# A change to a kernel

A Trainium2 kernel in raw Bass. Each change is traced through the code before it is run; then its result is given, and at the end why.

## The inputs

From the reference program:

~~~python
kernel_name = 'mk_conv_seq_d4_conv_nhwc256_r2_e030a0'
~~~

The reference program's inputs, by name, type and shape:

~~~text
x: float32 [4, 64, 128, 128]
L0_conv_w1: float32 [16, 64]
L0_conv_bn1_gamma: float32 [16]
L0_conv_bn1_beta: float32 [16]
L0_conv_bn1_mean: float32 [16]
L0_conv_bn1_var: float32 [16]
L0_conv_x_min: float32 [16, 4]
L0_conv_x_max: float32 [16, 4]
L0_conv_y_min: float32 [16, 4]
L0_conv_y_max: float32 [16, 4]
L0_conv_bn2_gamma: float32 [64]
L0_conv_bn2_beta: float32 [64]
L0_conv_bn2_mean: float32 [64]
L0_conv_bn2_var: float32 [64]
L1_conv_ln1_w: float32 [4, 64]
L1_conv_ln1_b: float32 [4, 64]
L1_conv_ln2_w: float32 [4, 64]
L1_conv_ln2_b: float32 [4, 64]
L1_conv_w1: float32 [4, 2, 64, 64]
L1_conv_w2: float32 [4, 2, 64, 64]
L1_conv_b1: float32 [4, 2, 64]
L1_conv_b2: float32 [4, 2, 64]
L1_conv_mlp_w1: float32 [4, 64, 256]
L1_conv_mlp_b1: float32 [4, 256]
L1_conv_mlp_w2: float32 [4, 256, 64]
L1_conv_mlp_b2: float32 [4, 64]
L2_conv_w1: float32 [16, 64]
L2_conv_bn1_gamma: float32 [16]
L2_conv_bn1_beta: float32 [16]
L2_conv_bn1_mean: float32 [16]
L2_conv_bn1_var: float32 [16]
L2_conv_x_min: float32 [16, 4]
L2_conv_x_max: float32 [16, 4]
L2_conv_y_min: float32 [16, 4]
L2_conv_y_max: float32 [16, 4]
L2_conv_bn2_gamma: float32 [64]
L2_conv_bn2_beta: float32 [64]
L2_conv_bn2_mean: float32 [64]
L2_conv_bn2_var: float32 [64]
L3_conv_w1: float32 [16, 64]
L3_conv_bn1_gamma: float32 [16]
L3_conv_bn1_beta: float32 [16]
L3_conv_bn1_mean: float32 [16]
L3_conv_bn1_var: float32 [16]
L3_conv_x_min: float32 [16, 4]
L3_conv_x_max: float32 [16, 4]
L3_conv_y_min: float32 [16, 4]
L3_conv_y_max: float32 [16, 4]
L3_conv_bn2_gamma: float32 [64]
L3_conv_bn2_beta: float32 [64]
L3_conv_bn2_mean: float32 [64]
L3_conv_bn2_var: float32 [64]
~~~

## The kernel

This version passes the check below. Parts that the changes do not touch are left out, as marked.

~~~python
from contextlib import ExitStack
import numpy as np
import concourse.bass as bass
from concourse import mybir
F32 = mybir.dt.float32
F16 = mybir.dt.float16
I32 = mybir.dt.int32
ALU = mybir.AluOpType
ACT = mybir.ActivationFunctionType
AX = mybir.AxisListType
P = 128
B, C = 4, 64
NB = 4
K = C // NB
HALF = P // 2
L = 4
HID = 256
HC = HID // P
KW = P // 2 + 1
THR = 0.01
BANK = 512
UNITS = 4 * B
RING = 8
U_ROWS = HALF // 4
U_CHUNKS = U_ROWS * P // BANK
BN1_EPS, BN2_EPS, LN_EPS = 1e-5, 1e-3, 1e-5
(DELTA_Z, DELTA, IDENT, DFT_W, DFT_H, DFT_HI, IDFT_E, IDFT_O, SYM_E, SYM_O, CENTRE,
# ... lines 28 to 33 stand in the diff
    out[DELTA] = n[None, :] - n[:, None]
    out[DELTA_Z] = n[None, :] - z_rows()[:, None]
    out[IDENT] = np.eye(P)
# ... lines 37 to 44 stand in the diff
    real[0], real[HALF] = 1 / P, np.cos(turn[HALF]) / P
    imag = -2 * np.sin(turn[1:HALF]) / P
    out[IDFT_E][:KW], out[IDFT_E][KW:] = real, imag
# ... lines 48 to 53 stand in the diff
    return out.astype(np.float32)
def chain(eng, sem, count, ins):
    count[0] += 1
    ins.then_inc(sem, 1)
    eng.wait_ge(sem, count[0])
def clear(nc, sems):
    nums = sorted(s.num for s in sems)
    starts = [n for n in nums if n - 1 not in nums]
    for a in starts:
        b = a
        while b in nums:
            b += 1
        nc.gpsimd.sem_clear(range(a, b))
def box_layer(nc, layer, const, w, turns, src, dst, zd, s_par, s_z_out):
    tag = f"box{layer}"
    par_before, z_before = 16 * layer * N_PAR, layer * 16 * UNITS // 4
    with ExitStack() as ctx:
        def sb(name, shape):
            return ctx.enter_context(nc.sbuf_tensor(f"{tag}_{name}", shape, F32))
        def psum(name):
            return ctx.enter_context(nc.psum_tensor(f"{tag}_{name}", [P, BANK], F32))
        def sem(name):
            return ctx.enter_context(nc.semaphore(f"{tag}_{name}"))
        banks = [psum(f"bank{i}") for i in range(8)]
# ... lines 78 to 130 left out
        with nc.Block() as block:
# ... lines 132 to 172 left out
            def _(pool):
# ... lines 174 to 181 left out
                def store_unit(t):
                    b, part = divmod(t, UNITS // B)
                    pool.wait_ge((s_z_dve, s_z_act)[t % 2], t // 2 + 1)
                    to = zd[b].rearrange("k (t j r) q -> t j k (r q)", t=UNITS // B, j=2 * U_CHUNKS)[part]
                    pool.dma_start(to, zs[:, t % 4, :]).then_inc(s_z_out[t % 4], 16)
                def make_raw(i, u):
                    if not is_first_group(i):
                        pool.wait_ge(s_taps, i * 3 + u - 2)
                    for axis in range(2):
                        e = edges[:, axis, :, bass.ds((i * 3 + u) * NB, NB)]
                        d = delta[:, axis, None, None, :].broadcast_to([P, 2, NB, P])
                        ins = nc.gpsimd.tensor_tensor(raw[:, u, 2 * axis:2 * axis + 2], d,
                                                      e[:, :, :, None].broadcast_to([P, 2, NB, P]), ALU.add)
# ... lines 195 to 210 left out
            def _(dve):
                n = [0]
                V = nc.vector
                def make_taps(i, u, part):
                    k = i * 3 + u
                    r = raw[:, u].rearrange("p (a m) n i -> p a m (n i)", a=2)
                    if part == 0:
                        dve.wait_ge(s_raw, k + 1)
                        V.tensor_scalar(raw[:, u], raw[:, u], 0.0, 1.0, ALU.max, ALU.min).then_inc(s_clip, 1)
                    elif part == 1:
# ... lines 221 to 224 left out
                        V.tensor_tensor(taps[:, u].rearrange("p a n i -> p a (n i)"), r[:, :, 0], r[:, :, 1],
                                        ALU.subtract).then_inc(s_taps, 1)
# ... lines 227 to 230 left out
                V.tensor_reduce(w1_half[:], ident[0:2 * K, 0:2 * K].rearrange("p (h k) -> p h k", h=2), AX.X, ALU.add)
                dve.wait_ge(s_bn1_turn, 1)
                chain(dve, s_step, n, V.tensor_copy(bn1c[:], banks[0][:, 0:4]))
                V.tensor_scalar(inv1c[:], bn1c[:, 0:1], BN1_EPS, None, ALU.add).then_inc(s_var, 1)
# ... lines 235 to 243 left out
                V.tensor_tensor(bias1[:, 1:2], bn1c[:, 3:4], bias1[:, 0:1], ALU.subtract).then_inc(s_bias1, 1)
                dve.wait_ge(s_w1_turn, 1)
                V.tensor_copy(w1bd[:], banks[0][:, 4:4 + 2 * K]).then_inc(s_w1, 1)
                def second_bn():
                    dve.wait_ge(s_par, par_before + 16 * N_PAR)
                    V.tensor_scalar(t2[:, 0, :], bn2[:, 3, :], BN2_EPS, None, ALU.add).then_inc(s_var, 1)
# ... lines 250 to 253 left out
                    V.tensor_tensor(t2[:, 1, :], edges[:, 0, 0, :], edges[:, 0, 1, :], ALU.subtract)
                    chain(dve, s_step, n, V.tensor_tensor(t2[:, 2, :], edges[:, 1, 0, :], edges[:, 1, 1, :],
                                                          ALU.subtract))
                    V.tensor_tensor(bias2, bn2[:, 1, :], bias2, ALU.subtract)
# ... lines 258 to 262 left out
                for t in range(0, UNITS, 2):
# ... lines 264 to 266 left out
                    V.tensor_scalar(zs[:, t % 4, :], banks[z_banks[t % 4]][:], bias1[:, 1:2], None, ALU.add
# ... lines 268 to 278 left out
                def group(i):
                    for l in range(steps(i)):
# ... lines 281 to 286 left out
                        V.tensor_tensor(summed[:, l % 2], pre[:, l % 2], res, ALU.add).then_inc(s_sum, 1)
# ... lines 288 to 292 left out
            def _(act):
# ... lines 294 to 320 left out
                def group(i):
                    for l in range(steps(i)):
# ... lines 323 to 326 left out
                        nc.scalar.activation(half1[:, l % 2], banks[l % 2].rearrange("p (n i) -> p n i", n=NB),
                                             ACT.Copy).then_inc(s_h1, 1)
# ... lines 329 to 335 left out
            def _(pe):
# ... lines 337 to 342 left out
                for t in range(UNITS):
# ... lines 344 to 346 left out
                    for j in range(U_CHUNKS):
                        mm = nc.tensor.matmul(banks[z_banks[t % 4]][j * 2 * K:(j + 1) * 2 * K, :], w1bd[:],
                                              xc[:, t % RING, j * BANK:(j + 1) * BANK], start=True, stop=True)
                    mm.then_inc(s_z_mm, 1)
# ... lines 351 to 363 left out
                def second(i, l):
# ... lines 365 to 374 left out
                    for j in range(NB):
                        h, t = half1[:, l % 2, j, :], taps[:, u, 1, j, :]
                        mm = nc.tensor.matmul(banks[2 + l % 3][:, j * P:(j + 1) * P], t if turns else h,
                                              h if turns else t, start=True, stop=True)
                    mm.then_inc(s_f2, 1)
# ... lines 380 to 391 left out
def box_rows(nc, layer, const, w, src, dst, zd, table, kept, s_early, s_early_par, s_last, s_par, s_z_out):
# ... lines 393 to 395 left out
    with ExitStack() as ctx:
# ... lines 397 to 400 left out
        def sem(name):
            return ctx.enter_context(nc.semaphore(f"{tag}_{name}"))
        banks = [psum(f"bank{i}") for i in range(8)]
# ... lines 404 to 425 left out
        s_turn, s_rows_dve, s_rows_act = sem("turn"), sem("rows_dve"), sem("rows_act")
# ... lines 427 to 434 left out
        def four(a):
            return a.rearrange("p (n i) -> p n i", n=4)
        def reverse(a):
            return four(a)[:, :, ::-1]
        with nc.Block() as block:
            @block.sync
            def _(sp):
                for t in range(UNITS // 2, UNITS):
# ... lines 443 to 445 left out
                    hs = slice((3 - g) * P // 4, (4 - g) * P // 4)
# ... lines 447 to 474 left out
            def _(pool):
# ... lines 476 to 483 left out
                def store_unit(t):
                    b, g = divmod(t, UNITS // B)
                    pool.wait_ge((s_z_dve, s_z_act)[t % 2], t // 2 + 1)
                    to = zd[b].rearrange("(g r j) k q -> g (j k) r q", g=UNITS // B, j=8)[g]
                    pool.dma_start(to, four(zs[:, t % 4])).then_inc(s_z_out[t % 4], 16)
# ... lines 489 to 495 left out
            def _(dve):
                n = [0]
                V = nc.vector
                V.tensor_reduce(w1_half[:], ident[0:2 * K, 0:2 * K].rearrange("p (h k) -> p h k", h=2), AX.X, ALU.add)
                dve.wait_ge(s_early_par, 16 * (2 + 4 * P // K))
                V.tensor_scalar(inv1c[:], bn1c[:, 0:1], BN1_EPS, None, ALU.add).then_inc(s_var, 1)
# ... lines 502 to 509 left out
                V.tensor_tensor(bias1[:, 1:2], bn1c[:, 3:4], bias1[:, 0:1], ALU.subtract).then_inc(s_bias1, 1)
                dve.wait_ge(s_w1_turn, 1)
                V.tensor_copy(w1bd[:], banks[0][:, 4:4 + 2 * K]).then_inc(s_w1, 1)
                def make_table():
                    dve.wait_ge(s_par, par_before + 16 * N_PAR)
                    V.tensor_scalar(t2[:, 0, :], bn2[:, 3, :], BN2_EPS, None, ALU.add).then_inc(s_var, 1)
                    dve.wait_ge(s_ends, 16 * 4)
                    for m in range(2):
                        ins = V.tensor_scalar(ramps[:, m], line[:], ends[:, m:m + 1], None, ALU.add)
# ... lines 519 to 522 left out
                    V.tensor_tensor(ramps[:, 0], ramps[:, 0], ramps[:, 1], ALU.subtract).then_inc(s_table, 1)
                def second_bn():
# ... lines 525 to 528 left out
                    V.tensor_tensor(t2[:, 1, :], edges[:, 0, 0, :], edges[:, 0, 1, :], ALU.subtract)
                    chain(dve, s_step, n, V.tensor_tensor(t2[:, 2, :], edges[:, 1, 0, :], edges[:, 1, 1, :],
                                                          ALU.subtract))
                    V.tensor_tensor(bias2, bn2[:, 1, :], bias2, ALU.subtract)
# ... lines 533 to 535 left out
                def z_out(t):
# ... lines 537 to 539 left out
                    V.tensor_scalar(zs[:, t % 4], banks[z_banks[t % 2]][:], bias1[:, 1:2], None, ALU.add
# ... lines 541 to 543 left out
                for t in range(UNITS + 1):
                    if t < UNITS:
                        for j in (1, 3):
# ... lines 547 to 549 left out
                            V.tensor_copy(reverse(rows[:, t % 2, j]), four(banks[turn_banks[j]])).then_inc(s_rows_dve, 1)
# ... lines 551 to 559 left out
                for s in range(STEPS):
# ... lines 561 to 563 left out
                    V.tensor_tensor(summed[:, s % 2], pre[:, s % 2], x[:, :, :, s].rearrange("p b h -> p (b h)"), ALU.add
# ... lines 565 to 567 left out
            def _(act):
# ... lines 569 to 583 left out
                for t in range(UNITS + 1):
                    if t < UNITS:
                        for j in (0, 2):
# ... lines 587 to 589 left out
                            nc.scalar.activation(reverse(rows[:, t % 2, j]), four(banks[turn_banks[j]]), ACT.Copy
# ... lines 591 to 596 left out
                def first_out(f):
# ... lines 598 to 604 left out
                    nc.scalar.activation(half1[:, k % 2, :, b], four(banks[f % 2]), ACT.Copy).then_inc(s_h1, 1)
# ... lines 606 to 619 left out
            def _(pe):
                for t in range(UNITS + 1):
# ... lines 622 to 625 left out
                    if t < UNITS:
# ... lines 627 to 631 left out
                        for j in range(4):
                            if t >= 1:
                                pe.wait_ge((s_rows_act, s_rows_dve)[j % 2], 2 * t - 1 + j // 2)
                            for r in range(4):
                                h = P - 2 - 32 * g - 8 * r - 2 * j
                                mm = nc.tensor.transpose(banks[turn_banks[j]][:, r * P:(r + 1) * P],
                                                         x[:, b, h:h + 2].rearrange("p h c -> p (h c)"), ident[:])
                            mm.then_inc(s_turn, 1)
                    u = t - 1
                    if u >= 0:
# ... lines 642 to 647 left out
                        for j in range(4):
                            mm = nc.tensor.matmul(banks[z_banks[u % 2]][j * 2 * K:(j + 1) * 2 * K, :], w1bd[:],
                                                  rows[:, u % 2, j], start=True, stop=True)
                        mm.then_inc(s_z_mm, 1)
# ... lines 652 to 684 left out
N_PAR = 4 + 4 + 2
N_CHUNK = 17
GROUPS = C // 4
HB = 8
BLOCKS = P // HB
SH = 2 * HB
LOADS = 4
INVERSES = HALF // HB
SETS = 4
RUNS = B * L
N_WLOAD = 26
RSQRT_GUESS = 0x5F3759DF
CUBIC = 3.0 / 8.0
ROOT_STEPS = 11
def image_of(n):
    return n // 8 * 2 + n % 2
def layer_of(n):
    return n // 2 % L
def fresh(n):
    return n < 0 or layer_of(n) == L - 1
def fresh_count(n):
# ... lines 706 to 712 stand in the diff
CLOSED = (0, 1, 7, 8, 9, 11)
NEXT_SLOTS = (48, 49, 51, 53)
def parts_before(slot):
    if slot <= FORWARD_SLOT:
        return sum(slot > s for s in REST_SLOTS)
    if slot <= SPECTRUM_SLOT:
        return U_FORWARD + 4 * (slot - FORWARD_SLOT)
# ... lines 720 to 726 stand in the diff
def chunk(i):
    return 1 if i == 0 else 4
def first_kw(i):
    return HALF if i == 0 else 4 * (i - 1)
def strip_row(k, u):
    return 112 - SH * k if u else SH * k
def block_row(q):
    return strip_row(q // 4, q // 2 % 2) + q % 2 * HB
def strip_pieces(k, u):
    if not u:
        return [(0, SH * k, SH)]
    return [(0, 113 - SH * k, SH)] if k else [(0, 113, SH - 1), (SH - 1, HALF, 1)]
def has_second(number):
    return 0 <= number < SETS * RUNS
def has_first(number):
    return 0 <= number < SETS * RUNS
FIRST_ROOT, END_ROOT = -7, SETS * RUNS - 1
def strips_of(r):
    if (r + 1) % SETS:
        order = ((1, 0, 3), (2, 0, 2), (1, 1, 1), (2, 1, 0))
    else:
# ... lines 748 to 758 left out
def root_step(nc, dve, step, n, view, j):
    V = nc.vector
# ... lines 761 to 763 left out
    if j == 0:
        ins = V.scalar_tensor_tensor(out=v, in0=total, scalar=-1.0 / (C * C), in1=total, op0=ALU.mult, op1=ALU.mult)
    elif j == 1:
        ins = V.scalar_tensor_tensor(out=v, in0=total_sq, scalar=1.0 / C, in1=v, op0=ALU.mult, op1=ALU.add)
    elif j == 2:
        ins = V.tensor_scalar(v, v, 0.0, LN_EPS, ALU.max, ALU.add)
    elif j == 3:
        ins = V.tensor_scalar(r.bitcast(I32), v.bitcast(I32), -0.5, float(RSQRT_GUESS), ALU.mult, ALU.add)
    elif j in (4, 8):
        ins = V.tensor_tensor(total, r, r, ALU.mult)
    elif j == 5:
        ins = V.tensor_tensor(total, total, v, ALU.mult)
    elif j == 6:
        ins = V.scalar_tensor_tensor(out=total, in0=total, scalar=-10.0 / 3.0, in1=total, op0=ALU.add, op1=ALU.mult)
    elif j == 7:
        ins = V.scalar_tensor_tensor(out=r, in0=total, scalar=5.0, in1=r, op0=ALU.add, op1=ALU.mult)
    elif j == 9:
        ins = V.scalar_tensor_tensor(out=total, in0=total, scalar=-0.5 * CUBIC ** 3, in1=v, op0=ALU.mult, op1=ALU.mult)
    else:
        ins = V.scalar_tensor_tensor(out=r, in0=total, scalar=1.5 * CUBIC, in1=r, op0=ALU.add, op1=ALU.mult)
    n[0] += 1
    return ins.then_inc(step, 1)
def afno_layers(nc, const, w, src, dst, kept, early, s_early, s_early_par, s_last):
    with ExitStack() as ctx:
        def sb(name, shape, dtype=F32):
            return ctx.enter_context(nc.sbuf_tensor(f"a_{name}", shape, dtype))
        def sem(name):
            s = ctx.enter_context(nc.semaphore(f"a_{name}"))
            sems.append(s)
            return s
        def psum(name, cols=BANK):
            return ctx.enter_context(nc.psum_tensor(f"a_{name}", [P, cols], F32))
        sems = []
        wide = psum("wide", 2 * BANK)
        turned, result = psum("turned"), psum("result")
        bank = [psum(f"bank{i}") for i in range(4)]
        images = kept["images"]
        x = images[:, B - 1].rearrange("p (h c) -> p h c", c=C)
        y = [images[:, i].rearrange("p (c q) -> p c q", q=P) for i in range(2)]
        taken = [0]
        def third(cols):
            a = taken[0]
            taken[0] += cols
# ... lines 807 to 813 stand in the diff
        sq = sb("sq", [P, SH, C])
        odd = sb("odd", [P, HB, C])
        upper = sb("upper", [P, C, SH])
        stage = sb("stage", [P, 2, SH, C])
        xf = sb("xf", [P, BANK])
        o1 = sb("o1", [P, BANK])
        o2 = sb("o2", [P, 3, 4, 2, C])
        mag = sb("mag", [P, 2, 4, 2, C])
        ends = sb("ends", [P, 2, 2, C])
        stat = sb("stat", [P, 4, SETS, 2, 2 * SH])
        ident = kept["ident"]
        dft_w = kept["dft_w"]
        dft_h, dft_hi, idft_e, idft_o, sym_e, sym_o = (
            sb(n, [P, P]) for n in ("dft_h", "dft_hi", "idft_e", "idft_o", "sym_e", "sym_o"))
        mix1_fold, mix2 = sb("mix1_fold", [P, L, P]), sb("mix2", [P, L, P])
        mix1_b, mix1_b0 = sb("mix1_b", [P, L]), sb("mix1_b0", [P, L])
        mix2_b = sb("mix2_b", [P, L, 2 * C])
        up_fold, up_b, up_b2 = third(L * HID).rearrange("p (l q) -> p l q", l=L), sb("up_b", [P, L, HC]), sb("up_b2", [P, L, HC])
        down, down_b = third(L * HC * C).rearrange("p (l j c) -> p l j c", l=L, j=HC), sb("down_b", [P, L])
        ln1, ln2 = sb("ln1", [P, L, 2]), sb("ln2", [P, L, 2])
        room = hidden[:].rearrange("p r j q -> p (r j q)")
        mix1, mix1_s = (room[:, i * L * P:(i + 1) * L * P].rearrange("p (l q) -> p l q", l=L) for i in range(2))
        up, up_s = (room[:, (2 + 2 * i) * L * P:(4 + 2 * i) * L * P].rearrange("p (l q) -> p l q", l=L) for i in range(2))
        centre = room[:, 6 * L * P:6 * L * P + P]
        s_const, s_wscaled, s_wfold, s_wready = (sem(n) for n in ("const", "wscaled", "wfold", "wready"))
        s_w = sem("w")
        s_raw = [sem(f"raw{i}") for i in range(2)]
        s_spill, s_reload = [sem(f"spill{i}") for i in range(8)], [sem(f"reload{i}") for i in range(8)]
        s_stage_out = [sem(f"stage_out{i}") for i in range(2)]
        s_stage = sem("stage")
        s_step, s_act_step = sem("step"), sem("act_step")
        s_sq, s_sq_read, s_root, s_y, s_fold = (sem(n) for n in ("sq", "sq_read", "root", "y", "fold"))
# ... lines 846 to 852 stand in the diff
        def four(a):
            return a.rearrange("p (a b) -> p a b", a=4)
        def rows(a):
            return a.rearrange("p (h c) -> p h c", c=C)
        def squares_of(r, kind, u):
# ... lines 858 to 863 stand in the diff
            return 16 * (n + 1) * len(strip_pieces(k, u))
        def staged(k, u, n):
            i = stored_count(n)
            return 16 * (SETS * i + k + 1 + (i + 1 if u else 0))
        def strip_of(n, k, u):
            row = strip_row(k, u)
            return stage[:, u] if fresh(n) and n > -2 else x[:, row:row + SH]
        def copy_spectrum(i, copy, negate, eng, step, count):
            ps, cs = four(bank[i % 4]), slice(4 * i, 4 * i + 4)
            re, im = ps[:, :, 0:KW].rearrange("p c k -> p k c"), ps[:, :, KW:P].rearrange("p c k -> p k c")
            copy(g[HALF:P, 1:KW - 1, 0, cs], im[HALF:P])
            chain(eng, step, count, negate(g[HALF:P, :, 1, cs], re[HALF:P]))
            copy(g[0:HALF + 1, :, 0, cs], re[0:HALF + 1])
            return copy(g[0:HALF + 1, 1:KW - 1, 1, cs], im[0:HALF + 1])
        def periods():
            for n in range(-2, RUNS + 1):
                for q in range(BLOCKS if n < RUNS else 2):
                    yield n, q
        def parts(n, q, s, inverse, forward, spectrum, backward):
            for u in parts_in(q, s):
                if u < U_FORWARD:
                    if 0 <= n < RUNS:
                        inverse(n, INVERSES // 2 + u)
                elif 0 <= n + 1 < RUNS:
                    if u < U_SPECTRUM:
                        forward(n + 1, u - U_FORWARD)
                    elif u < U_BACKWARD:
                        spectrum(n + 1, u - U_SPECTRUM)
                    elif u < U_NEXT:
                        backward(n + 1, u - U_BACKWARD)
                    else:
                        inverse(n + 1, u - U_NEXT)
        with nc.Block() as block:
            @block.sync
            def _(sp):
                def load_raw(n):
                    if n >= 0:
                        sp.wait_ge(s_iw, INVERSES * n + 1)
                    for i in range(LOADS):
                        cs = slice(i * C // LOADS, (i + 1) * C // LOADS)
                        sp.dma_start(y[n % 2][:, cs, :], src[image_of(n + 2)][:, cs, :]).then_inc(s_raw[n % 2], 16)
# ... lines 905 to 925 left out
                for t, i in ((ident, IDENT), (dft_w, DFT_W), (dft_h, DFT_H), (dft_hi, DFT_HI), (idft_e, IDFT_E),
# ... lines 927 to 929 left out
                for n, q in periods():
                    if (n, q) == (RUNS - 1, 4):
                        sp.wait_ge(s_iw, INVERSES * n + 1)
                        with nc.allow_non_contiguous_dma("small parameters"):
                            for to, what in early:
                                sp.dma_start(to, what).then_inc(s_early_par, 16)
# ... lines 936 to 961 left out
            def _(pool):
# ... lines 963 to 988 left out
                def inverse(n, j):
                    pool.wait_ge(s_odd, INVERSES * n + j + 1)
                    pool.wait_ge(s_even, INVERSES * n + j + 1)
                    lo, m = 120 - HB * j, HB if j else HB - 1
                    if j == 0:
                        G.tensor_tensor(x[:, P - 1:P], x[:, P - 1:P], odd[:, HB - 1:HB], ALU.add)
                    if j in POOL_ODD:
                        G.tensor_tensor(x[:, HB * j:HB * j + HB], x[:, HB * j:HB * j + HB], odd[:, ::-1], ALU.add)
                    G.tensor_tensor(x[:, lo:lo + m], x[:, lo:lo + m], odd[:, 0:m], ALU.subtract).then_inc(s_x_up, 1)
# ... lines 998 to 1008 left out
                def next_y(n, k, u):
# ... lines 1010 to 1016 left out
                    to = upper[:] if u else y[n % 2][:, :, SH * k:SH * k + SH]
                    G.tensor_tensor(to, strip_of(n, k, u).rearrange("p h c -> p c h"), std.broadcast_to([P, C, SH]),
                                    ALU.mult).then_inc(s_y, 1)
                def fold(n, k, half):
                    number, m = SETS * (n + 2) + k, SH if k else SH - 1
                    yn, here = y[n % 2], slice(113 - SH * k, 113 - SH * k + m)
                    mirrored = slice(P - here.start, P - here.stop, -1)
                    if half == 0:
                        pool.wait_ge(s_y, 2 * number + 2)
                        if k == 0:
                            G.tensor_copy(yn[:, :, HALF:HALF + 1], upper[:, :, SH - 1:SH])
                        G.tensor_tensor(yn[:, :, here], yn[:, :, mirrored], upper[:, :, 0:m], ALU.subtract)
                    else:
                        G.tensor_tensor(yn[:, :, mirrored], yn[:, :, mirrored], upper[:, :, 0:m], ALU.add
# ... lines 1031 to 1035 left out
                def masked(n, j):
                    before, mask = N_CHUNK * n, mask_of(j)
                    kw, lo = first_kw(j), 1 if j < 2 else 0
                    pool.wait_ge(s_top, 2 * (before + j + 1))
                    if j < 2:
                        ins = G.tensor_tensor(ends[:, 1 - j], o2[:, j % 3, 0], mask[:, 0:1].broadcast_to([P, 2, C]), ALU.mult)
                    if j > 0:
                        for r in range(2):
                            to = slice(r * HALF + kw + lo, r * HALF + kw + 4)
                            ins = G.tensor_tensor(y[n % 2][:, :, to].rearrange("p c k -> p k c"), o2[:, j % 3, lo:4, r],
                                                  mask[:, lo:4], ALU.mult)
# ... lines 1047 to 1066 left out
            def _(dve):
# ... lines 1068 to 1078 left out
                def fold_weights():
                    for l in range(L):
                        dve.wait_ge(s_wfold, l + 1)
                        V.tensor_copy(mix1_fold[:, l], bank[l][:, 0:P])
                        V.tensor_copy(up_fold[:, l], bank[l][:, P:P + HID])
                        V.scalar_tensor_tensor(out=mix1_b0[:, l:l + 1], in0=bank[l][:, P + HID:P + HID + 1], scalar=float(P),
                                               in1=mix1_b[:, l:l + 1], op0=ALU.mult, op1=ALU.add)
                        V.tensor_tensor(up_b2[:, l], bank[l][:, P + HID + 1:P + HID + 1 + HC], up_b[:, l], ALU.add
                                        ).then_inc(s_wready, 1)
                def inverse(n, j):
                    ev, od = rows(bank[2 * (j % 2)]), rows(bank[2 * (j % 2) + 1])
                    here, lo, m = slice(HB * j, HB * j + HB), 120 - HB * j, HB if j else HB - 1
# ... lines 1091 to 1094 left out
                    V.tensor_tensor(x[:, here], ev, x[:, here], ALU.add)
                    V.tensor_tensor(x[:, lo:lo + m], ev[:, ::-1][:, 0:m], x[:, lo:lo + m], ALU.add).then_inc(s_even, 1)
# ... lines 1097 to 1101 left out
                    row = slice(HB * j + HB - m, HB * j + HB)
                    V.tensor_tensor(x[:, row], od[:, 0:m][:, ::-1], x[:, row], ALU.add).then_inc(s_x, 1)
                def forward(n, i):
                    if i % 2 == 0:
                        if i == 0:
                            if n:
                                dve.wait_ge(s_iw, INVERSES * n)
                            V.memset(g[0:HALF, 0:KW:KW - 1, 1, :], 0.0)
                            V.memset(g[HALF:P, 0:KW:KW - 1, 0, :], 0.0).then_inc(s_zero, 1)
                            dve.wait_ge(s_zero, 2 * n + 1)
                        dve.wait_ge(s_fw, GROUPS * n + i + 1)
                        copy_spectrum(i, V.tensor_copy, lambda o, a: V.tensor_scalar(o, a, -1.0, None, ALU.mult),
                                      dve, s_step, count).then_inc(s_g_dve, 1)
                def spectrum(n, t):
                    m1, before = y[n % 2], N_CHUNK * n
                    if t == 0:
                        dve.wait_ge(s_g_dve, GROUPS // 2 * (n + 1))
                        dve.wait_ge(s_g_act, GROUPS // 2 * (n + 1))
                        V.memset(g[HALF:HALF + 1, 0:KW:KW - 1, 1, :], 0.0).then_inc(s_zero, 1)
                    j = t - 2
                    if 0 <= j < N_CHUNK:
                        k = chunk(j)
                        dve.wait_ge(s_mix2, before + j + 1)
                        if j >= 3:
                            dve.wait_ge(s_masked, before + j - 2)
                        V.tensor_tensor(o2[:, j % 3, 0:k].rearrange("p k r c -> p k (r c)"), four(bank[3])[:, 0:k],
                                        mix2_b[:, layer_of(n), None, :].broadcast_to([P, k, P]), ALU.add
                                        ).then_inc(s_o2, 1)
                    if t == 10:
                        dve.wait_ge(s_sym, n + 1)
                        V.tensor_copy(m1[:, :, 0:KW:KW - 1].rearrange("p c k -> p k c"),
                                      bank[1][:, 0:2 * C].rearrange("p (k c) -> p k c", k=2)).then_inc(s_ends, 1)
                    for j in ((t - 3,) if t < N_CHUNK + 1 else (t - 3, t - 2)):
                        if 0 <= j < N_CHUNK:
                            masks(n, j)
                def masks(n, j):
                    before = N_CHUNK * n
                    k, top = chunk(j), mask_of(j)
                    dve.wait_ge(s_o2, before + j + 1)
                    if before + j >= 3:
                        dve.wait_ge(s_masked, before + j - 2)
                    V.tensor_reduce(top[:, 0:k], o2[:, j % 3, 0:k].rearrange("p k r c -> p k c r"), AX.X, ALU.max,
                                    apply_absolute_value=True).then_inc(s_top, 1)
# ... lines 1145 to 1154 stand in the diff
                    V.tensor_tensor(x[:, row:row + HB], rows(result), x[:, row:row + HB], ALU.add).then_inc(s_res, 1)
                def sum_up(r, kind, u, part):
                    if kind == 1:
                        n, k = divmod(r + 1, SETS)
                        row = strip_row(k, u)
                        strip = x[:, row:row + SH]
                    else:
                        n, k = divmod(r + 7, SETS)
                        n -= 2
                        strip = strip_of(n, k, u)
                    to = stat[:, part, r % SETS, kind - 1, u * SH:(u + 1) * SH]
                    if part == 0:
                        if kind == 1:
                            dve.wait_ge(s_x_up if u or k == 1 else s_x, INVERSES * n + 2 * k + 2)
                        elif fresh(n):
                            dve.wait_ge(s_stage, 2 * (SETS * fresh_count(n) + k) + u + 1)
                        else:
                            dve.wait_ge(s_res, BLOCKS * n + 4 * k + 2 * u + 2)
                        V.tensor_reduce(to, strip, AX.X, ALU.add)
                    else:
                        dve.wait_ge(s_sq, squares_before(r, kind, u) + 1)
                        V.tensor_reduce(to, squares_of(r, kind, u), AX.X, ALU.add).then_inc(s_sq_read, 1)
                def root(r, js):
                    lo, hi = 0 if has_second(r + 1) else 1, 2 if has_first(r + 7) else 1
# ... lines 1179 to 1184 left out
                    for j in js:
                        root_step(nc, dve, s_step, count, lambda p: stat[:, p, r % SETS, lo:hi, :], j)
# ... lines 1187 to 1235 left out
            def _(act):
                A = nc.scalar.activation
                count = [0]
                def inverse(n, j):
# ... lines 1240 to 1243 left out
                    A(odd[:].rearrange("p h c -> p (h c)"), bank[2 * (j % 2) + 1][:], ACT.Copy).then_inc(s_odd, 1)
                def forward(n, i):
                    if i % 2 == 1:
                        if i == 1:
                            act.wait_ge(s_zero, 2 * n + 1)
                        act.wait_ge(s_fw, GROUPS * n + i + 1)
                        copy_spectrum(i, lambda o, a: A(o, a, ACT.Copy), lambda o, a: A(o, a, ACT.Copy, scale=-1.0),
                                      act, s_act_step, count).then_inc(s_g_act, 1)
                def spectrum(n, t):
                    before, l = N_CHUNK * n, layer_of(n)
                    j = t - 1
                    if 0 <= j < N_CHUNK:
                        cols = chunk(j) * P
                        if j == 0:
                            act.wait_ge(s_wready, l + 1)
                        act.wait_ge(s_mix1, before + j + 1)
                        if before + j >= 2:
                            act.wait_ge(s_mix2, before + j - 1)
                        if j == 1 and n:
                            act.wait_ge(s_x_up, INVERSES * n)
                        first = 0
                        if j == 1:
                            A(o1_of(j)[:, 0:1], bank[2][:, 0:1], ACT.Relu, bias=mix1_b0[:, l:l + 1])
                            first = 1
                        A(o1_of(j)[:, first:cols], bank[2][:, first:cols], ACT.Relu, bias=mix1_b[:, l:l + 1]
                          ).then_inc(s_o1, 1)
                    if t < N_CHUNK:
                        cols = chunk(t) * P
                        act.wait_ge(s_fh, before + t + 1)
                        if t >= 1:
# ... lines 1274 to 1283 stand in the diff
                    if j == 0 and i >= 2:
                        act.wait_ge(s_down, i - 1)
                    A(hidden[:, i % 2, j], wide[:], ACT.Gelu, bias=up_b2[:, l, j:j + 1]).then_inc(s_hid, 1)
                def operand(i):
                    act.wait_ge(s_tr, i + 1)
                    if i >= 2:
                        act.wait_ge(s_up, HC * (i - 1))
                    A(yc[:, i % 2], turned[:], ACT.Copy).then_inc(s_yc, 1)
                def mlp_delta(i):
                    l = layer_of(i // BLOCKS)
                    act.wait_ge(s_down, i + 1)
                    if i >= 1:
                        act.wait_ge(s_back, i)
                    A(delta[:], result[:], ACT.Identity, bias=down_b[:, l:l + 1]).then_inc(s_delta, 1)
                def square(r, kind, u):
                    if kind == 1:
                        n, k = divmod(r + 1, SETS)
                        act.wait_ge(s_x_up if u or k == 1 else s_x, INVERSES * n + 2 * k + 2)
                        row = strip_row(k, u)
                        strip = x[:, row:row + SH]
                    else:
                        n, k = divmod(r + 7, SETS)
# ... lines 1306 to 1316 left out
                    A(squares_of(r, kind, u), strip, ACT.Square).then_inc(s_sq, 1)
                def fill_stage(n, k, u):
# ... lines 1319 to 1325 left out
                    for a, h, m in strip_pieces(k, u):
                        ins = A(strip_of(n, k, u)[:, a:a + m], y[n % 2][:, :, h:h + m].rearrange("p c h -> p h c"), ACT.Copy)
# ... lines 1328 to 1359 left out
                    if q == 12:
                        for strip in strips_at(n, q)[1:]:
                            square(*strip)
                    if q in CLOSED and 0 <= Q - 1 < BLOCKS * RUNS:
                        mlp_delta(Q - 1)
                    if q % 4 == 0:
                        m, k = (n, q // 4 - 1) if q else (n - 1, SETS - 1)
                        if -2 <= m and m + 2 < RUNS and fresh(m):
                            fill_stage(m, k, 1)
            @block.tensor
            def _(pe):
                M = nc.tensor.matmul
                pe.wait_ge(s_const, 16 * 8)
                for l in range(L):
                    pe.wait_ge(s_wscaled, 2 * l + 2)
                    M(bank[l][:, 0:P], centre, mix1_s[:, l], start=True, stop=True)
                    M(bank[l][:, P:P + HID], centre, up_s[:, l], start=True, stop=True)
                    M(bank[l][:, P + HID:P + HID + 1], mix1[0:C, l], ln1[0:C, l, 1:2], start=True, stop=True)
                    for j in range(HC):
                        mm = M(bank[l][:, P + HID + 1 + j:P + HID + 2 + j], up[0:C, l, j * P:(j + 1) * P], ln2[0:C, l, 1:2],
                               start=True, stop=True)
# ... lines 1381 to 1388 stand in the diff
                    ev, od = bank[2 * (j % 2)], bank[2 * (j % 2) + 1]
                    low = P - HB - HB * j + 1
                    M(ev[:], idft_e[:], iy[:, HB * j:HB * j + HB], start=True, stop=True)
                    if j == 0:
                        M(od[:, (HB - 1) * C:], idft_e[:], iy[:, HALF:HALF + 1], start=True, stop=True)
                    high = min(low + HB, P)
                    M(od[:, 0:(high - low) * C], idft_o[:], iy[:, low:high], start=True, stop=True).then_inc(s_iw, 1)
                def forward(n, i):
                    if i == 0:
                        pe.wait_ge(s_fold, SETS * (n + 1))
                        if n:
                            pe.wait_ge(s_x, INVERSES * n - 1)
                        else:
                            pe.wait_ge(s_wready, L)
                    if i == 2 and n:
                        pe.wait_ge(s_x, INVERSES * n)
                    if i >= 4:
                        pe.wait_ge((s_g_dve, s_g_act)[i % 2], GROUPS // 2 * n + i // 2 - 1)
                    for c in range(4):
                        mm = M(bank[i % 4][:, c * P:(c + 1) * P], y[n % 2][:, 4 * i + c, :], dft_w[:], start=True, stop=True)
                    mm.then_inc(s_fw, 1)
                def spectrum(n, t):
                    before, l = N_CHUNK * n, layer_of(n)
                    def first_mix(j):
# ... lines 1413 to 1416 left out
                        M(bank[2][:, 0:cols], mix1_fold[:, l], xf[:, 0:cols], start=True, stop=True).then_inc(s_mix1, 1)
                    def second_mix(j):
# ... lines 1419 to 1421 left out
                        for k in range(chunk(j)):
                            mm = M(bank[3][:, k * P:(k + 1) * P], o1_of(j)[:, k * P:(k + 1) * P], mix2[:, l],
                                   start=True, stop=True)
                        mm.then_inc(s_mix2, 1)
                    if t == N_CHUNK:
                        second_mix(t - 2)
                    if 0 <= t - 1 < N_CHUNK:
                        first_mix(t - 1)
                    if t < N_CHUNK:
                        if t == 0:
                            pe.wait_ge(s_g_dve, GROUPS // 2 * (n + 1))
                            pe.wait_ge(s_g_act, GROUPS // 2 * (n + 1))
                            pe.wait_ge(s_zero, 2 * n + 2)
                        else:
                            pe.wait_ge(s_xf, before + t)
                        for k in range(chunk(t)):
                            mm = M(bank[0][:, k * P:(k + 1) * P], g[:, first_kw(t) + k].rearrange("p r c -> p (r c)"),
                                   dft_h[:], start=True, stop=True)
                        mm.then_inc(s_fh, 1)
                    if t >= 2 and t != N_CHUNK:
                        second_mix(t - 2)
                    if t == 8:
                        pe.wait_ge(s_masked, before + 2)
                        M(bank[1][:, 0:2 * C], sym_e[:], ends[:, :, 0, :], start=True, stop=False)
                        M(bank[1][:, 0:2 * C], sym_o[:], ends[:, :, 1, :], start=False, stop=True).then_inc(s_sym, 1)
                def backward(n, i):
# ... lines 1448 to 1457 stand in the diff
                    pe.wait_ge(s_yc, i + 1)
                    if i or j:
                        pe.wait_ge(s_hid, HC * i + j)
                    for half in range(2):
                        cs = slice(half * C, (half + 1) * C)
                        mm = M(wide[:, half * BANK:(half + 1) * BANK], up_fold[cs, l, j * P:(j + 1) * P], yc[cs, i % 2],
                               start=True, stop=True)
                    mm.then_inc(s_up, 1)
                def mlp_down(i):
                    l = layer_of(i // BLOCKS)
                    pe.wait_ge(s_hid, HC * (i + 1))
                    if i:
                        pe.wait_ge(s_res, i)
                    for j in range(HC):
                        for half in range(2):
                            mm = M(result[half * C:(half + 1) * C, :], down[:, l, j, :],
                                   hidden[:, i % 2, j, half * BANK:(half + 1) * BANK], start=j == 0, stop=j == HC - 1)
                    mm.then_inc(s_down, 1)
                def turn(i):
                    pe.wait_ge(s_y2, i + 1)
                    if i:
                        pe.wait_ge(s_yc, i)
                    for h in range(HB // 2):
                        mm = nc.tensor.transpose(turned[:, h * P:(h + 1) * P], y2[:, i % 2, h * P:(h + 1) * P], ident[:])
                    mm.then_inc(s_tr, 1)
                def turn_back(i):
                    pe.wait_ge(s_delta, i + 1)
                    for k in range(HB // 2):
                        mm = nc.tensor.transpose(result[:, k * P:(k + 1) * P], delta[:, k * P:(k + 1) * P], ident[:])
                    mm.then_inc(s_back, 1)
                def turns(Q):
                    if 0 <= Q - 2 < BLOCKS * RUNS:
                        turn_back(Q - 2)
                    if 0 <= Q + 1 < BLOCKS * RUNS:
                        turn(Q + 1)
                for n, q in periods():
                    Q = BLOCKS * n + q
                    turns_first = q in CLOSED or q == BACKWARD_SLOT // 4
# ... lines 1496 to 1510 left out
LAYER_INPUTS = {
# ... lines 1512 to 1516 left out
def build(nc, ins, out):
    const = ins["constants"]
    part = {t: {n: ins[f"{t}_{n}"] for n in names} for t, names in LAYER_INPUTS.items()}
# ... lines 1520 to 1531 left out
    with nc.semaphore("par") as s_par, ExitStack() as ctx:
# ... lines 1533 to 1535 left out
        box_layer(nc, 0, const, edges(part["L0_conv"], "x", "y"), True,
                  channels_first(x), lambda b: turned[b], z[0], s_par, s_z_out)
        with nc.sbuf_tensor("images", [P, B, P * C], F32) as images, nc.sbuf_tensor("ident", [P, P], F32) as ident, \
                nc.sbuf_tensor("dft_w", [P, P], F32) as dft_w:
            w1, bn1c = dft_w[0:2 * K, 0:C], dft_w[:, C:C + 4]
            kept = {"images": images, "ident": ident, "dft_w": dft_w, "w1": w1, "bn1c": bn1c}
            part2 = part["L2_conv"]
# ... lines 1543 to 1545 left out
            afno_layers(nc, const, part["L1_conv"], turned, rows, kept, early, s_early, s_early_par, s_last)
# ... lines 1547 to 1549 left out
        box_layer(nc, 2, const, edges(part["L3_conv"], "y", "x"), True, channels_first(planes),
                  lambda b: out[b].rearrange("c h w -> h c w"), z[2], s_par, s_z_out)
def kernel(**inputs):
# ... lines 1553 to 1556 left out
    arrays = {n: np.ascontiguousarray(inputs[n]) for n in names}
# ... lines 1558 to 1564 left out
~~~

## The check

Each version is built for the chip and then run in the instruction-level simulator with its race detector on. The run must end, and the outputs must be finite and agree with the reference within bounds. A version can fail by a data race, a semaphore race, a deadlock, NaN or inf, wrong values, a read of memory that it has not written, or a refusal by the build. The simulator fills memory that was never written with NaN and refuses most reads of bytes that still belong to an earlier tile.

## Change 1, to the kernel above

~~~diff
--- before.py
+++ after.py
@@ -28,6 +28,8 @@
  N_CONST) = range(12)
 def z_rows():
     return np.arange(P).reshape(2, UNITS // B, U_CHUNKS, -1).transpose(1, 2, 0, 3).reshape(-1)
+def row_frequencies():
+    return np.arange(P).reshape(HALF, 2).T.reshape(-1)
 def constants():
     n = np.arange(P)
     out = np.zeros((N_CONST, P, P))
@@ -37,8 +39,12 @@
     turn = 2 * np.pi * (np.outer(n, n) % P) / P
     out[DFT_H] = np.cos(turn)
     out[DFT_H][HALF + 1:] = -np.sin(turn[HALF + 1:])
-    out[DFT_HI] = np.cos(turn)
-    out[DFT_HI][:, HALF + 1:] = np.sin(turn[:, HALF + 1:])
+    kh = row_frequencies()
+    out[DFT_H] = out[DFT_H][:, kh]
+    quarter = HALF // 2
+    out[DFT_HI][:, 0:quarter] = np.cos(turn[kh, 0:quarter])
+    out[DFT_HI][:, quarter:HALF - 1] = np.sin(turn[kh, P - quarter + 1:])
+    out[DFT_HI][:, HALF - 1] = np.where(kh % 2, np.sin(turn[kh, P - quarter]), np.cos(turn[kh, quarter]))
     out[DFT_W][:, :KW] = np.cos(turn[:, :KW]) / P
     out[DFT_W][:, KW:] = -np.sin(turn[:, 1:KW - 1]) / P
     real = 2 * np.cos(turn[:KW]) / P
@@ -48,6 +54,7 @@
     out[IDFT_O][0], out[IDFT_O][HALF] = real[0], real[HALF]
     out[IDFT_O][1:HALF], out[IDFT_O][KW:] = -imag, real[1:HALF]
     mirror = np.eye(P)[-n % P]
+    mirror = mirror[kh][:, kh]
     out[SYM_E], out[SYM_O] = (np.eye(P) + mirror) / 2, (np.eye(P) - mirror) / 2
     for h in range(2):
         out[CENTRE][h * C:(h + 1) * C, h * C:(h + 1) * C] = np.eye(C) - 1 / C
@@ -706,7 +713,7 @@
     return sum(fresh(m) for m in range(-2, n) if m + 2 < RUNS)
 def stored_count(n):
     return fresh_count(n) - 1
-U_INVERSE, U_FORWARD, U_SPECTRUM, U_BACKWARD, U_NEXT, U_END = 0, 4, 20, 39, 55, 59
+U_INVERSE, U_FORWARD, U_SPECTRUM, U_BACKWARD, U_NEXT, U_END = 0, 4, 20, 39, 47, 51
 REST_SLOTS = (3, 7, 17, 18)
 FORWARD_SLOT, SPECTRUM_SLOT, BACKWARD_SLOT = 19, 23, 44
 POOL_ODD = (2, 3)
@@ -720,7 +727,7 @@
     if slot <= BACKWARD_SLOT:
         return min(U_SPECTRUM + slot - SPECTRUM_SLOT, U_BACKWARD)
     if slot <= NEXT_SLOTS[0]:
-        return U_BACKWARD + 4 * (slot - BACKWARD_SLOT)
+        return U_BACKWARD + 2 * (slot - BACKWARD_SLOT)
     return U_NEXT + sum(slot > s for s in NEXT_SLOTS)
 def parts_in(q, s):
     return range(parts_before(4 * q + s), parts_before(4 * q + s + 1))
@@ -807,7 +814,7 @@
             assert taken[0] <= P * C
             return images[:, 2, a:a + cols]
         g = sb("g", [P, KW, 2, C])
-        iy = g[:].rearrange("p k r c -> p (k r c)")[:, 0:C * P].rearrange("p (h c) -> p h c", c=C)
+        iy = g[:].rearrange("p k r c -> p (k r) c")
         hidden = third(2 * HC * 2 * BANK).rearrange("p (r j q) -> p r j q", r=2, j=HC)
         delta = third(BANK)
         y2, yc = (third(2 * BANK).rearrange("p (r q) -> p r q", r=2) for _ in range(2))
@@ -846,7 +853,7 @@
         s_zero, s_fw, s_g_dve, s_g_act = (sem(n) for n in ("zero", "fw", "g_dve", "g_act"))
         s_fh, s_xf, s_mix1, s_o1, s_mix2, s_o2 = (sem(n) for n in ("fh", "xf", "mix1", "o1", "mix2", "o2"))
         s_top, s_masked, s_sym, s_ends = (sem(n) for n in ("top", "masked", "sym", "ends"))
-        s_ih, s_iy = sem("ih"), [sem("iy_dve"), sem("iy_act")]
+        s_ih, s_even_rows, s_iy = sem("ih"), sem("even_rows"), [sem("iy_dve"), sem("iy_act")]
         s_iw, s_odd, s_even, s_x, s_x_up = (sem(n) for n in ("iw", "odd", "even", "x", "x_up"))
         s_y2, s_tr, s_yc, s_up, s_hid, s_down, s_delta, s_back, s_res = (
             sem(n) for n in ("y2", "tr", "yc", "up", "hid", "down", "delta", "back", "res"))
@@ -858,6 +865,10 @@
             return mag[:].rearrange("p t k r c -> p (t k r) c") if in_mag(r, kind, u) else sq[:]
         def o1_of(j):
             return odd[:].rearrange("p h c -> p (h c)") if j % 2 else o1[:]
+        def even_rows_of(i):
+            return (o1 if i % 2 else xf)[:].rearrange("p (c h) -> p h c", h=HALF)
+        def of_kh(i, odd_kh):
+            return bank[2 * (i % 2) + odd_kh].rearrange("p (c h) -> p h c", h=HALF)
         def mask_of(j):
             return mag[:, j % 3 // 2, :, j % 3 % 2]
         def spilled(k, u, n):
@@ -1145,10 +1156,16 @@
                     dve.wait_ge(s_top, 2 * (before + j) + 1)
                     V.tensor_scalar(top[:, 0:k], top[:, 0:k], THR, None, ALU.is_gt).then_inc(s_top, 1)
                 def backward(n, i):
-                    if i % 2 == 0:
-                        dve.wait_ge(s_ih, GROUPS * n + i + 1)
-                        V.tensor_copy(iy[:, :, 4 * i:4 * i + 4], four(bank[i % 4]).rearrange("p c h -> p h c")
-                                      ).then_inc(s_iy[0], 1)
+                    e, o, cs, quarter = even_rows_of(i), of_kh(i, 1), slice(8 * i, 8 * i + 8), HALF // 2
+                    dve.wait_ge(s_ih, C // 8 * n + i + 1)
+                    dve.wait_ge(s_even_rows, C // 8 * n + i + 1)
+                    for t in range(2):
+                        lo = (0, P - quarter + 1)[t]
+                        V.tensor_tensor(iy[:, lo:lo + quarter - t, cs], e[:, quarter * t:quarter * (t + 1) - t],
+                                        o[:, quarter * t:quarter * (t + 1) - t], ALU.add)
+                    V.tensor_tensor(iy[:, quarter + 1:HALF + 1, cs][:, ::-1], e[:, 0:quarter], o[:, 0:quarter], ALU.subtract)
+                    V.tensor_tensor(iy[:, HALF + 1:P - quarter, cs][:, ::-1], o[:, quarter:HALF - 1], e[:, quarter:HALF - 1],
+                                    ALU.subtract).then_inc(s_iy[0], 1)
                 def residual(i):
                     row = block_row(i % BLOCKS)
                     dve.wait_ge(s_back, i + 1)
@@ -1274,10 +1291,13 @@
                             act.wait_ge(s_mix1, before + t)
                         A(xf[:, 0:cols], bank[0][:, 0:cols], ACT.Copy).then_inc(s_xf, 1)
                 def backward(n, i):
-                    if i % 2 == 1:
-                        act.wait_ge(s_ih, GROUPS * n + i + 1)
-                        A(iy[:, :, 4 * i:4 * i + 4], four(bank[i % 4]).rearrange("p c h -> p h c"), ACT.Copy
-                          ).then_inc(s_iy[1], 1)
+                    cs, quarter = slice(8 * i, 8 * i + 8), HALF // 2
+                    act.wait_ge(s_ih, C // 8 * n + i + 1)
+                    if i >= 2:
+                        act.wait_ge(s_iy[0], C // 8 * n + i - 1)
+                    A(even_rows_of(i)[:], of_kh(i, 0), ACT.Copy).then_inc(s_even_rows, 1)
+                    A(iy[:, quarter, cs], of_kh(i, 0)[:, HALF - 1], ACT.Copy)
+                    A(iy[:, P - quarter, cs], of_kh(i, 1)[:, HALF - 1], ACT.Copy).then_inc(s_iy[1], 1)
                 def gelu(i, j):
                     l = layer_of(i // BLOCKS)
                     act.wait_ge(s_up, HC * i + j + 1)
@@ -1381,8 +1401,8 @@
                     mm.then_inc(s_wfold, 1)
                 def inverse(n, j):
                     if j == 0:
-                        pe.wait_ge(s_iy[0], GROUPS // 2 * (n + 1))
-                        pe.wait_ge(s_iy[1], GROUPS // 2 * (n + 1))
+                        pe.wait_ge(s_iy[0], C // 8 * (n + 1))
+                        pe.wait_ge(s_iy[1], C // 8 * (n + 1))
                     elif j >= 2:
                         pe.wait_ge(s_x, INVERSES * n + j - 1)
                         pe.wait_ge(s_odd, INVERSES * n + j - 1)
@@ -1448,10 +1468,16 @@
                     if i == 0:
                         pe.wait_ge(s_masked, N_CHUNK * (n + 1))
                         pe.wait_ge(s_ends, n + 1)
-                    if i >= 4:
-                        pe.wait_ge(s_iy[i % 2], GROUPS // 2 * n + i // 2 - 1)
-                    for c in range(4):
-                        mm = M(bank[i % 4][:, c * P:(c + 1) * P], y[n % 2][:, 4 * i + c, :], dft_hi[:], start=True, stop=True)
+                    if i >= 2:
+                        pe.wait_ge(s_iy[0], C // 8 * n + i - 1)
+                        pe.wait_ge(s_iy[1], C // 8 * n + i - 1)
+                    for c in range(8):
+                        for part in range(2):
+                            to = slice(part * HALF, (part + 1) * HALF)
+                            for odd_kh in range(2):
+                                kh = slice(odd_kh * HALF, (odd_kh + 1) * HALF)
+                                mm = M(bank[2 * (i % 2) + odd_kh][to, c * HALF:(c + 1) * HALF], y[n % 2][kh, 8 * i + c, to],
+                                       dft_hi[kh, 0:HALF], start=True, stop=True)
                     mm.then_inc(s_ih, 1)
                 def mlp_up(i, j):
                     l = layer_of(i // BLOCKS)
~~~

### Trace

1. Hunks in order.
- `row_frequencies` is added: even indices, then odd.
- DFT_H columns, DFT_HI rows and columns, and `mirror` are permuted by it. DFT_HI keeps 64 useful columns.
- U_NEXT and U_END become 47 and 51. The slot rate becomes 2.
- `iy` becomes a 130-row view of `g`.
- Semaphore `s_even_rows` is added, with views over `o1`/`xf` and over bank pairs 0,1 and 2,3.
- DVE, ACT and PE `backward` are rewritten to 8 units. The PE wait in `inverse` becomes `C // 8 * (n + 1)`.

2. Is the permutation consistent? `dft_h` is the moving operand, so its columns become kh: evens 0..63, odds 64..127. They pass through `xf` and `o1`, and `o1` is stationary in the second mix, so `o2` and `y` have permuted kh on partitions. The special bias writes `o1_of(j)[:, 0:1]`, which is kh=0, still column 0. `sym_e`/`sym_o` act on those partitions and `mirror[kh][:, kh]` permutes both sides. The masks and bias act per element. This is consistent.

3. Is the split algebra right? With θ = 2π·kh·h/128, cos(kh(64−h)) equals +cos for even kh and −cos for odd. So rows 0..31 are E+O and rows 64..33 are E−O; the line writes 33..64 reversed from columns 0..31.
At h=32 the odd cosine is zero, so row 32 is E alone. Columns 32..62 hold sin for h=97..127. sin(kh(192−h)) is −sin for even kh and +sin for odd, so rows 95..65 are O−E, as written. Row 96 needs odd kh only, and `np.where(kh % 2, sin, cos)` puts both singles in column 63. DVE rows 0..31, 33..64, 65..95 and 97..127 plus ACT rows 32 and 96 cover all 128 once. The numbers agree.

4. Slots: `parts_before(44)` is 39 and `parts_before(48)` is 39+2·4=47. Slots 44..47 give units 0..7, and four NEXT_SLOTS reach 51. The `inverse` index `u - U_NEXT` still runs 0..3. `iy` keeps offset h·64+c, so the matmuls in `inverse` read the same bytes.

5. PE operands: the stationary is `y[n % 2][kh, 8 * i + c, to]`, 64 by 64; the moving is `dft_hi[kh, 0:HALF]` on the same partitions; the output starts at partition 0 or 64. Eight c values times 64 columns fill 512 fp32, one bank. Do two row tiles meet in one bank? Kh 0..63 goes only to bank 0 or 2, kh 64..127 only to bank 1 or 3. The Trainium skill's PSUM page allows different column tiles in one bank. Every matmul starts afresh, so no accumulation depends on the bits.

6. Bank reuse. Unit 0 (banks 0,1) waits `s_masked` and `s_ends`; the latter follows the DVE read of bank 1. `s_masked` follows o2, mix2, o1 and mix1, so banks 0, 2 and 3 were read. Unit 2 at n=0 waits both `s_iy` ≥ 1, which unit 0 raises; unit 7 waits ≥ 6, unit 5's count. `inverse(n, 0)` waits 8(n+1) on both. PSUM write against read is closed.

7. `xf` and `o1` reuse. ACT writes `xf` for unit 0 after `s_ih`, which follows the PE's reads of `xf` and `o1` in the mixes. Unit 2 waits `s_iy[0]` ≥ 8n+1, after DVE finished with unit 0. DVE waits `s_even_rows` ≥ 8n+i+1 before reading `e`. Each DVE add has one SBUF and one PSUM input, within the one-PSUM-input rule. The next spectrum's write to `xf` waits `s_fh`, which depends on DVE's later `s_g_dve`. Closed.

8. Do ACT and DVE overlap in a PSUM bank inside one unit? Take unit 0 of n=0. ACT issues three instructions:
- `A(even_rows_of(i)[:], of_kh(i, 0), ACT.Copy).then_inc(s_even_rows, 1)`, reading bank 0;
- `A(iy[:, quarter, cs], of_kh(i, 0)[:, HALF - 1], ACT.Copy)`, reading bank 0;
- `A(iy[:, P - quarter, cs], of_kh(i, 1)[:, HALF - 1], ACT.Copy).then_inc(s_iy[1], 1)`, reading bank 1.

DVE waits `s_ih` ≥ 1 and `s_even_rows` ≥ 1, so it is released after the first instruction. Its four operations all read `of_kh(i, 1)`, bank 1. The third ACT instruction reads bank 1, all 128 partitions, with no wait between it and those four. `s_iy[1]` is awaited only by the PE, and DVE never waits for it.

9. Does it matter when both only read? The bytes differ (column 63 of each 64 against columns 0..62), and neither writes PSUM, so as plain data there is no conflict. The PSUM page, however, counts reads against reads: ScalarE read with VectorE read on one bank and quadrant raised the collision on every measured execute, disjoint columns included, and colliding readers mostly got wrong data. The second ACT instruction is short (8 elements), while DVE's four operations run over about 250 elements each, so overlap is the ordinary schedule. It recurs for units 1..7 with bank 3 or 1. No printed line orders the pair.

10. Did the old version have this? Its even units were read by DVE and odd units by ACT, each from its own bank. The sharing of bank 1 or 3 is therefore new in `backward`. In `inverse`, both engines read the odd bank, but lines 1097 to 1101 are left out, so they settle nothing.

11. Deadlock? DVE unit i needs ACT unit i; ACT unit i needs PE unit i and DVE unit i−2; PE unit i needs units i−2. This is acyclic, with two units per slot on every engine. The order of other work within slots 44..47 is in lines left out. The new semaphore is made through `sem`, so it joins the cleared list.

12. Weighing: arithmetic, slots, scratch reuse and PE tile positions hold. The one open fault is ACT's third read of bank 1 or 3 against DVE's reads there, unordered and met in the first backward unit. Whether the check reports read against read as a bank conflict is the remaining doubt. The forecast leans to a PSUM bank conflict there; a pass is the alternative.

Verdict before the run: it fails with a data race (chance of passing: 47 in 100).

### Result

The version failed with a data race.

~~~text
PsumBankConflict: PSUM bank conflict (core 0): DVE READ(a_bank1) and the earlier Activation READ(a_bank1) both use PSUM bank 5, partitions 0-31, and nothing orders them: the earlier instruction is Activation instruction #432 and engine DVE is only synchronized with Activation instructions through #430.
Prior Instruction I-13492 : ACT Activation out=[dt.float32@a_g_set+6144:[[8320, 128], [1, 8]]] in=[dt.float32@a_bank1_set+63:[[512, 128], [64, 8]], 0, 1, 0] func=ActivationFunctionType.Copy  update:S[a_iy_act]++1
Current Instruction I-5660 : DVE TensorTensor wait:S[a_even_rows]>=1 out=[dt.float32@a_g_set:[[8320, 128], [64, 32], [1, 8]]] in=[dt.float32@a_xf_set:[[512, 128], [1, 32], [64, 8]], dt.float32@a_bank1_set:[[512, 128], [1, 32], [64, 8]]] op=AluOpType.add 
~~~

## Trying a fix

Steps 8 and 9 found this fault. The message's prior read, Activation #432 at offset 63 of `a_bank1`, is the row-96 copy. DVE's `S[a_even_rows]>=1` covers Activation only through #430, the `even_rows_of(i)` copy. A repair must put the odd-bank read before that increment; swapping the two `iy` copies around it supplies this.

~~~diff
--- before.py
+++ after.py
@@ -1296,7 +1296,7 @@
                     if i >= 2:
                         act.wait_ge(s_iy[0], C // 8 * n + i - 1)
+                    A(iy[:, P - quarter, cs], of_kh(i, 1)[:, HALF - 1], ACT.Copy)
                     A(even_rows_of(i)[:], of_kh(i, 0), ACT.Copy).then_inc(s_even_rows, 1)
-                    A(iy[:, quarter, cs], of_kh(i, 0)[:, HALF - 1], ACT.Copy)
-                    A(iy[:, P - quarter, cs], of_kh(i, 1)[:, HALF - 1], ACT.Copy).then_inc(s_iy[1], 1)
+                    A(iy[:, quarter, cs], of_kh(i, 0)[:, HALF - 1], ACT.Copy).then_inc(s_iy[1], 1)
                 def gelu(i, j):
                     l = layer_of(i // BLOCKS)
~~~

`s_even_rows` now follows ACT's only odd-bank read, so DVE starts on bank 1 or 3 after it. The copy left behind reads bank 0 or 2, which DVE does not touch in `backward`; PE still waits for it through `s_iy[1]`. No count or wait changes, so no new deadlock arises. The remaining risk is a second fault in the scratch reuse of `xf` and `o1`, or in left-out lines, that the first report hid. Chance of passing: 84 in 100.

The patched version passed the check.

The run confirms that raising `s_even_rows` after ACT's odd-bank copy clears the reported conflict, and that nothing behind it fails the check; the patched version was not run on a chip. It cures the fault: the same three copies are issued, and DVE's existing wait now covers the short row-96 read. The try's "must" is too strict: a DVE wait on `s_iy[1]` for `C // 8 * n + i + 1` before its reads would order the pair too. Of the two `iy` copies only the row-96 copy moves across the increment; the row-32 copy was already behind it. No printed line shows another place to mend.

## Why change 1 failed

The deciding rule is on the Trainium skill's PSUM page: two engines that access one bank and quadrant must be ordered, reads against reads included, even at different columns. Before the change each unit of `backward` had one bank and one reader, DVE for even units and ACT for odd ones, so no DVE read and ACT read within `backward` needed ordering against each other.

A chip would be harmed if the reads overlap: the skill measured `PSUM_COLLISION` and wrong data for ScalarE reads with VectorE reads. This kernel on a chip: not run.

The trace in hindsight. The forecast was right, by the true cause; step 8 decided it. Step 12's open doubt, whether read against read is reported, is settled by the message. Recounted: 39 and 47 for the slots, waits of 1 and 6 for units 2 and 7 at n=0, and DVE operations of 256 or 248 elements all hold. One phrase of step 1 is false: `row_frequencies` permutes only the rows of DFT_HI, while its columns are chosen anew (h of 0..31, then 97..127, then the mixed column 63), as step 3 itself reads them. Step 10 left `inverse` open because of unprinted lines, and step 11 left other work in slots 44..47 open; the patched version passed with both as they were. No second fault showed.

To carry over. When a change splits the evacuation of PSUM banks between ScalarE and VectorE, list for each bank every read by either engine, small leftover columns included, and check that waits order every two reads by different engines that share a bank and quadrant, in either direction.
